# A change to a kernel

A Trainium2 kernel in Tile for eight cores. Each change is traced through the code before it is run; then its result is given, and at the end why.

## The inputs

From the reference program:

~~~python
kernel_name = 'mk_hybrid_d1_jaxref_r8_ff60ff'
~~~

The reference program's inputs, by name, type and shape, before any split over the cores:

~~~text
L0_attn_a_x: bfloat16 [8, 256, 256]
L0_attn_a_q_a_w: bfloat16 [192, 256]
L0_attn_a_q_b_w: bfloat16 [2048, 192]
L0_attn_a_kv_a_w: bfloat16 [128, 256]
L0_attn_a_kv_b_w: bfloat16 [3072, 64]
L0_attn_a_o_w: bfloat16 [256, 2048]
L0_attn_b_wq: bfloat16 [256, 16, 128]
L0_attn_b_wk: bfloat16 [256, 16, 128]
L0_attn_b_wv: bfloat16 [256, 16, 128]
L0_attn_b_wo: bfloat16 [16, 128, 256]
L0_ffn_Wg: bfloat16 [8, 256, 256]
L0_ffn_Wu: bfloat16 [8, 256, 256]
L0_ffn_Wd: bfloat16 [8, 256, 256]
L0_ffn_Wr: bfloat16 [256, 8]
L0_ffn_temperature: bfloat16 [1]
~~~

## The kernel

This version passes the check below.

~~~python
from collections import deque
import numpy as np
import ml_dtypes
from concourse import mybir
import concourse.bass as bass
F = mybir.dt.float32
B = mybir.dt.bfloat16
A = mybir.ActivationFunctionType
O = mybir.AluOpType
E = mybir.EngineType
BF = ml_dtypes.bfloat16
CENTER = 1.0 / np.e
LOWER = 0.5 - np.log(4.0 / 3.0)
def input_shard_spec():
    every = ("core_a", "core_b", "hbm")
    return {"L0_attn_a_x": (every, None, None), "L0_attn_a_o_w": (None, every)}
def _consts():
    ident = np.eye(128, dtype=np.float32)
    perm = np.zeros((128, 384), np.float32)
    for j in range(64):
        perm[j, j] = perm[j, 64 + j] = 1.0
        perm[64 + j, 128 + j] = perm[64 + j, 192 + j] = 1.0
    for i in range(32):
        for base in (256, 320):
            perm[64 + 2 * i + 1, base + 2 * i] = -1.0
            perm[64 + 2 * i, base + 2 * i + 1] = 1.0
    t = np.arange(256, dtype=np.float32)[None, :]
    tha = (1.0 / 10000.0 ** (np.arange(0, 64, 2, dtype=np.float32) / 64)).astype(np.float32)
    anga = tha[(np.arange(128) % 64) // 2][:, None] * t
    thb = np.power(np.float32(10000.0), -np.arange(64, dtype=np.float32) / 64)
    angb = thb[np.arange(128) % 64][:, None] * t
    c0 = np.concatenate([ident, perm], 1).astype(BF)
    c1 = np.concatenate([np.cos(anga), np.sin(anga), np.cos(angb), np.sin(angb), -np.sin(angb)], 1).astype(BF)
    return c0, c1
def kernel(tc, ins, outs):
    nc = tc.nc
    V, S, G, T = nc.vector, nc.scalar, nc.gpsimd, nc.tensor
    out = outs[0]
    c0, c1 = _consts()
    c0d = nc.inline_tensor(c0, name="const_perm")
    c1d = nc.inline_tensor(c1, name="const_rope")
    with tc.sbuf_pool(name="wts", bufs=1) as wp, tc.sbuf_pool(name="acts", bufs=1) as ap_, \
            tc.sbuf_pool(name="work", bufs=4) as wk, tc.sbuf_pool(name="work6", bufs=6) as wk6, tc.sbuf_pool(name="work8", bufs=10) as w8, tc.sbuf_pool(name="work2", bufs=2) as w2p, tc.sbuf_pool(name="small", bufs=4) as sm, tc.psum_pool(name="ps", bufs=8) as pp:
        def ps(shape, dt=F):
            return pp.tile(shape, dt, tag="ps", name="ps")
        def bc(ap, n):
            return ap.unsqueeze(1).to_broadcast([128, n, ap.shape[-1]])
        ow = wp.tile([128, 2, 256], B, name="ow")
        nc.gpsimd.dma_start(out=ow[:], in_=ins["L0_attn_a_o_w"].rearrange("(c p) f -> p c f", p=128))
        kvbv = wp.tile([128, 2, 64], B, name="kvbv")
        pid = nc.gpsimd.partition_id()
        mine_v = ins["L0_attn_a_kv_b_w"].rearrange("(r i j) c -> r j i c", i=2, j=192)[bass.ds(pid, 1), 64:192]
        nc.gpsimd.dma_start(out=kvbv[:], in_=mine_v.rearrange("o j i c -> (o j) i c"))
        x0 = ap_.tile([128, 2, 256], B, name="x0")
        nc.sync.dma_start(out=x0[:], in_=ins["L0_attn_a_x"][0].rearrange("(t p) e -> p t e", p=128))
        C0 = wp.tile([128, 512], B, name="C0")
        nc.scalar.dma_start(out=C0[:], in_=c0d[:, :])
        kva = wp.tile([128, 256], B, name="kva")
        nc.sync.dma_start(out=kva[:], in_=ins["L0_attn_a_kv_a_w"][:, :])
        qa = wp.tile([96, 2, 256], B, name="qa")
        nc.scalar.dma_start(out=qa[:], in_=ins["L0_attn_a_q_a_w"].rearrange("(t p) e -> p t e", p=96))
        kvb = ins["L0_attn_a_kv_b_w"].rearrange("(h j) c -> j h c", j=192)
        bd = wp.tile([128, 16, 128], B, name="bd")
        nc.scalar.dma_start(out=bd[0:64, :, 0:64], in_=kvb[0:64])
        qb = [wp.tile([128, 4, 192], B, name=f"qb{g}") for g in range(4)]
        qbv = ins["L0_attn_a_q_b_w"].rearrange("(h p) r -> p h r", p=128)
        C1 = wp.tile([128, 5, 256], B, name="C1")
        c1v = c1d[:, :].rearrange("p (a t) -> p a t", a=5)
        for g in range(4):
            nc.sync.dma_start(out=qb[g][:], in_=qbv[:, g * 4:(g + 1) * 4, :])
            if g == 0:
                nc.sync.dma_start(out=C1[:, 0:2, :], in_=c1v[:, 0:2, :])
        wr = wp.tile([128, 2, 8], B, name="wr")
        nc.sync.dma_start(out=wr[:], in_=ins["L0_ffn_Wr"].rearrange("(c p) e -> p c e", p=128))
        tmp_t = wp.tile([128, 1], B, name="tmp_t")
        nc.sync.dma_start(out=tmp_t[:], in_=ins["L0_ffn_temperature"][None, :].to_broadcast([128, 1]))
        wg = wp.tile([128, 2, 8, 256], B, name="wg")
        wu = wp.tile([128, 2, 8, 256], B, name="wu")
        wd = wp.tile([128, 2, 8, 256], B, name="wd")
        for e0 in (0, 4):
            for wt, nm in ((wg, "L0_ffn_Wg"), (wu, "L0_ffn_Wu"), (wd, "L0_ffn_Wd")):
                for c in range(2):
                    nc.sync.dma_start(out=wt[:, c, e0:e0 + 4, :],
                                      in_=ins[nm][e0:e0 + 4].rearrange("e (c p) f -> c p e f", p=128)[c])
        nc.sync.dma_start(out=C1[:, 2:5, :], in_=c1v[:, 2:5, :])
        wq = wp.tile([128, 2, 2, 16, 64], B, name="wq")
        wk_ = wp.tile([128, 2, 2, 16, 64], B, name="wk")
        wv = wp.tile([128, 2, 2048], B, name="wv")
        wo = wp.tile([128, 16, 256], B, name="wo")
        for wt, nm in ((wq, "L0_attn_b_wq"), (wk_, "L0_attn_b_wk")):
            src = ins[nm].rearrange("(c p) h (eo d) -> c p eo h d", p=128, eo=2)
            for c in range(2):
                for eo in range(2):
                    nc.sync.dma_start(out=wt[:, c, eo], in_=src[c][:, eo])
        nc.sync.dma_start(out=wv[:], in_=ins["L0_attn_b_wv"].rearrange("(c p) h d -> p c (h d)", p=128))
        nc.sync.dma_start(out=wo[:], in_=ins["L0_attn_b_wo"].rearrange("h p m -> p h m"))
        ident = C0[:, 0:128]
        perm = C0[:, 128:512]
        cosa, sina, cosb = C1[:, 0, :], C1[:, 1, :], C1[:, 2, :]
        sinpm = C1[:, 3:5, :]
        msched = tc.manual_schedule(engines={E.PE, E.Activation, E.DVE, E.Pool})
        msched.__enter__()
        wrm = wp.tile([128, 512], B, name="wrm")
        V.memset(wrm[:], 0.0)
        mhalf = wp.tile([128, 1], F, name="mhalf")
        G.memset(mhalf[:], -0.5)
        V.memset(bd[0:64, :, 64:128], 0.0)
        V.memset(bd[64:128, :, 0:64], 0.0)
        m8c = [wp.tile([128, 8], F, name=f"m8c{i}") for i in range(2)]
        for m in m8c:
            V.memset(m[:], -2.0)
        cbias = wp.tile([128, 1], F, name="cbias")
        V.memset(cbias[:], 0.5 - CENTER)
        dmy = wp.tile([128, 1], F, name="dmy")
        V.memset(dmy[:], 0.0)
        cv = ap_.tile([128, 2, 65], B, name="cv")
        vs = [ap_.tile([128, 16, 129], B, name=f"vs{t}") for t in range(2)]
        wr32 = wp.tile([128, 2, 8], F, name="wr32")
        id32 = wp.tile([128, 128], F, name="id32")
        hrtmp = wp.tile([128, 1], F, name="hrtmp")
        def preload(func):
            S.activation(sm.tile([128, 1], F, name="dmo", tag="dmo")[:], dmy[:], func)
        pw_ = ps([128, 512])
        def warm(n):
            for _ in range(n):
                T.matmul(pw_[:], lhsT=wrm[:, 0:128], rhs=wrm[:], start=True, stop=True)
        bg = deque()
        def tick(n=1):
            for _ in range(n):
                if bg:
                    bg.popleft()()
        def flush():
            while bg:
                tick()
        def ln_ops(xt, xn):
            st = sm.tile([128, 6], F, name="st", tag="st")
            mv = sm.tile([128, 2], F, name="mv", tag="mv")
            rs = sm.tile([128, 1], F, name="rs", tag="rs")
            return [
                lambda: V.bn_stats(st[:], xt),
                lambda: V.bn_aggr(mv[:], st[:]),
                lambda: (V.tensor_scalar(rs[:], mv[:, 1:2], 1e-5, None, op0=O.add),
                         G.tensor_tensor(rs[:], rs[:], mhalf[:], op=O.pow)),
                lambda: V.tensor_scalar(xn[:], xt, mv[:, 0:1], rs[:], op0=O.subtract, op1=O.mult),
            ]
        def lnT(xn, xnT, x32=None):
            pt = ps([128, 2, 128], xn.dtype)
            for c in range(2):
                T.transpose(pt[:, c, :], xn[:, c * 128:(c + 1) * 128], ident if x32 is None else id32[:])
            S.copy(xnT, pt[:])
            if x32 is not None:
                S.copy(x32, pt[:])
        def route_ops(x32, t, wb):
            def tl(nm, n=8):
                return sm.tile([128, n], F, name=nm, tag="r_" + nm)
            th, nd, m1, w0, mx, mr, fb, se = [tl(n) for n in ("th", "nd", "m1", "w0", "mx", "mr", "fb", "se")]
            tt = tl("tt", 16)
            ws, ne, S1 = [tl(n, 1) for n in ("ws", "ne", "S1")]
            w = sm.tile([128, 8], B, name="w", tag="r_w")
            def spread(e0):
                pw = ps([128, 4, 128])
                for j in range(4):
                    T.matmul(pw[:, j, :], lhsT=w[:, e0 + j:e0 + j + 1].to_broadcast([128, 128]), rhs=ident, start=True, stop=True)
                S.copy(wb[:, e0:e0 + 4, :], pw[:])
            def first():
                z = ps([128, 8])
                for c in range(2):
                    T.matmul(z[:], lhsT=x32[:, c, :], rhs=wr32[:, c, :], start=c == 0, stop=c == 1)
                S.activation(th[:], z[:], A.Tanh, scale=hrtmp[:])
            return [
                first,
                lambda: (S.activation(nd[:], th[:], A.Abs, scale=0.5, bias=cbias[:]),
                         V.tensor_scalar(m1[:], th[:], 2.0 * LOWER - 1.0, None, op0=O.is_ge)),
                lambda: (S.activation(tt[:, 0:8], nd[:], A.Tanh, scale=5.0),
                         S.activation(tt[:, 8:16], nd[:], A.Tanh, scale=0.5 / 0.3),
                         V.scalar_tensor_tensor(m1[:], th[:], 0.0, m1[:], op0=O.is_le, op1=O.mult)),
                lambda: V.tensor_scalar(tt[:], tt[:], 1.0, 0.5, op0=O.add, op1=O.mult),
                lambda: V.reciprocal(tt[:], tt[:]),
                lambda: (V.max(mx[:], tt[:, 8:16]),
                         V.scalar_tensor_tensor(w0[:], tt[:, 0:8], 1.0, m1[:], op0=O.subtract, op1=O.mult, accum_out=ws[:])),
                lambda: V.tensor_copy(m8c[t][:, 0:2], mx[:, 0:2]),
                lambda: (V.match_replace(out=mr[:], in_to_replace=m8c[t][:], in_values=tt[:, 8:16], imm_value=1.0),
                         V.tensor_scalar(ne[:], ws[:], 1e-8, None, op0=O.is_lt)),
                lambda: V.tensor_tensor(fb[:], tt[:, 8:16], mr[:], op=O.subtract),
                lambda: V.scalar_tensor_tensor(se[:], fb[:], ne[:], w0[:], op0=O.mult, op1=O.add, accum_out=S1[:]),
                lambda: V.tensor_scalar(S1[:], S1[:], 1e-8, None, op0=O.max),
                lambda: V.reciprocal(S1[:], S1[:]),
                lambda: V.tensor_scalar(w[:], se[:], S1[:], None, op0=O.mult),
            ], (lambda: spread(0), lambda: spread(4))
        def gu(xnT, e, hU, between=lambda: None):
            pg = ps([128, 2, 2, 128])
            for i, wt in enumerate((wg, wu)):
                for f in range(2):
                    for c in range(2):
                        T.matmul(pg[:, i, f, :], lhsT=wt[:, c, e, f * 128:(f + 1) * 128], rhs=xnT[:, c, :], start=c == 0, stop=c == 1)
            sg = wk6.tile([128, 2, 128], B, name="sg", tag="s1")
            S.activation(sg[:], pg[:, 0], A.Silu)
            between()
            V.tensor_tensor(hU[:], pg[:, 1], sg[:], op=O.mult)
        def weigh(en, hT, hU, wb, e):
            en.tensor_tensor(hT[:], hU[:], bc(wb[:, e, :], 2), op=O.mult)
        def down(po, hT, e):
            for f in range(2):
                T.matmul(po[:], lhsT=hT[:, f, :], rhs=wd[:, f, e, :], start=e == 0 and f == 0, stop=e == 7 and f == 1)
        def ffn_plain(xs, xo):
            for t in range(2):
                xn = w2p.tile([128, 256], F, name="xnp", tag="accP0")
                xnT = wk.tile([128, 2, 128], B, name="xnTp", tag="t1")
                x32 = w2p.tile([128, 2, 128], F, name="x32p", tag="accP1")
                wb = wk.tile([128, 8, 128], B, name="wbp", tag="wbp", bufs=1)
                for op in ln_ops(xs[t][:], xn):
                    op()
                lnT(xn, xnT[:], x32[:])
                ops, sp = route_ops(x32, t, wb)
                for op in (*ops, *sp):
                    op()
                po = ps([128, 256])
                for e in range(8):
                    hT = wk.tile([128, 2, 128], B, name="hTp", tag="t2")
                    gu(xnT, e, hT)
                    weigh(V, hT, hT, wb, e)
                    down(po, hT, e)
                V.tensor_tensor(xo[t][:], po[:], xs[t][:], op=O.add)
        def ffn(xs, xo, first, mid, pool_until, lnT1_at, z1_at, s0_at, s1_at, after=None, next_ln=None, fill=0):
            N = 16
            xn = [w2p.tile([128, 256], F, name="xn32", tag="xn32") for _ in range(2)]
            xnT = [w2p.tile([128, 2, 128], B, name="xnT", tag="xnTf") for _ in range(2)]
            x32 = [w2p.tile([128, 2, 128], F, name="x32", tag="x32") for _ in range(2)]
            wb = [w2p.tile([128, 8, 128], B, name="wb", tag="wb") for _ in range(2)]
            hU, hT, po = {}, {}, {}
            first(xn[0])
            lnT(xn[0], xnT[0][:], x32[0][:])
            l1 = ln_ops(xs[1][:], xn[1])
            (r0, s0), (r1, s1) = [route_ops(x32[t], t, wb[t]) for t in range(2)]
            todo_w, todo_d = deque(), deque()
            n = 0
            while n < N or todo_w or todo_d:
                if n == 1:
                    bg.extend(r0)
                if n == lnT1_at:
                    warm(fill)
                    lnT(xn[1], xnT[1][:], x32[1][:])
                if n == z1_at:
                    bg.extend(r1)
                if n == s1_at:
                    flush()
                    for f in s1:
                        f()
                if n == s0_at:
                    for f in s0:
                        f()
                nd = len(todo_d)
                for _ in range(2 if n < 12 else 3):
                    if not todo_w or n <= (s0_at if todo_w[0] < 8 else s1_at - 1):
                        break
                    m = todo_w.popleft()
                    hT[m] = wk.tile([128, 2, 128], B, name="hT", tag="s3")
                    weigh(G if m % 2 == 0 and m < pool_until else V, hT[m], hU.pop(m), wb[m // 8], m % 8)
                    todo_d.append(m)
                mid(n, l1)
                if n < N:
                    hU[n] = w8.tile([128, 2, 128], B, name="hU", tag="s2")
                    todo_w.append(n)
                    gu(xnT[n // 8], n % 8, hU[n], lambda: tick(1))
                    if n == N - 1 and after is not None:
                        preload(after)
                for _ in range(min(2 if n < 12 else 3, nd)):
                    m = todo_d.popleft()
                    t, e = divmod(m, 8)
                    if e == 0:
                        po[t] = ps([128, 256])
                    down(po[t], hT.pop(m), e)
                    if e == 7:
                        V.tensor_tensor(xo[t][:], po[t][:], xs[t][:], op=O.add)
                        if t == 0 and next_ln is not None:
                            bg.extendleft(([*next_ln[:3], *[lambda: None] * 2, next_ln[3]])[::-1])
                            tick(2)
                    tick(1)
                tick(2)
                n += 1
            flush()
        warm(6)
        xnA = [w2p.tile([128, 256], B, name="xnb", tag="xnb") for t in range(2)]
        la, lb = [ln_ops(x0[:, t, :], xnA[t]) for t in range(2)]
        la[0](); lb[0](); la[1](); lb[1](); la[2](); lb[2]()
        V.tensor_copy(bd[64:128, :, 64:128], ident[64:128, 64:128].unsqueeze(1).to_broadcast([64, 16, 64]))
        la[3](); lb[3]()
        G.memset(cv[:, :, 64:65], 1.0)
        for t in range(2):
            G.memset(vs[t][:, :, 128:129], 1.0)
        qaT = wp.tile([128, 2, 256], B, name="qaT")
        kw = wp.tile([128, 2, 384], B, name="kw")
        for c in range(2):
            pk = ps([128, 384])
            T.matmul(pk[:], lhsT=kva[:, c * 128:(c + 1) * 128], rhs=perm, start=True, stop=True)
            S.copy(kw[:, c, :], pk[:])
        pt = ps([128, 2, 192], B)
        for c in range(2):
            for t in range(2):
                T.transpose(pt[:, c, t * 96:(t + 1) * 96], qa[:, t, c * 128:(c + 1) * 128], ident[0:96, 0:96])
        S.copy(qaT[:, :, 0:192], pt[:])
        S.copy(qaT[:, :, 192:256], pt[:, :, 128:192])
        wvo = wp.tile([128, 8, 256], B, name="wvo")
        def prep_wvo():
            po = ps([128, 2, 256], B)
            for i in range(2):
                for c in range(2):
                    T.transpose(po[:, i, c * 128:(c + 1) * 128], ow[:, c, i * 128:(i + 1) * 128], ident)
            owT = wp.tile([128, 2, 256], B, name="owT")
            V.tensor_copy(owT[:], po[:])
            yield
            pw = ps([128, 256])
            for i in range(2):
                T.matmul(pw[64 * i:64 * i + 64, :], lhsT=kvbv[:, i, :], rhs=owT[:, i, :], start=True, stop=True)
            wm = wp.tile([128, 256], B, name="wm")
            S.copy(wm[:], pw[:])
            with tc.collective(replica_groups=[list(range(8))], shared_outs=[wvo[:]], sems=1) as cc:
                cc.remote_dma_broadcast_einops(wvo[:], wm[:], remote_sem=cc.sems[0], repeat="R p f -> S p R f")
                cc.wait_inc(cc.sems[0], 16, acquire=[wvo[:]])
            yield
        share = prep_wvo()
        next(share)
        xnTa = ap_.tile([128, 2, 256], B, name="xnTa")
        for t in range(2):
            lnT(xnA[t], xnTa[:, :, t * 128:(t + 1) * 128])
        w2a = [wp.tile([128, 2, 4, 64], B, name=f"w2a{g}") for g in range(4)]
        w2b = [wp.tile([128, 4, 64], B, name=f"w2b{g}") for g in range(4)]
        def w2prep(*gs):
            for g in gs:
                pa = ps([128, 4, 2, 64])
                for j in range(4):
                    T.matmul(pa[:, j], lhsT=qb[g][:, j, 0:128], rhs=bd[:, 4 * g + j, :], start=True, stop=True)
                S.copy(w2a[g][:].rearrange("p k h d -> p h k d"), pa[:])
            for g in gs:
                pb = ps([128, 4, 64])
                for j in range(4):
                    for k in range(2):
                        T.matmul(pb[64 * k:64 * k + 64, j], lhsT=qb[g][:, j, 128:192], rhs=bd[:, 4 * g + j, 64 * k:64 * k + 64], start=True, stop=True)
                V.tensor_copy(w2b[g][:], pb[:])
        pq = ps([128, 2, 256])
        for m in range(2):
            for c in range(2):
                T.matmul(pq[:, m, :], lhsT=qaT[:, c, m * 128:(m + 1) * 128], rhs=xnTa[:, c, :], start=c == 0, stop=c == 1)
        xq = ap_.tile([128, 2, 256], B, name="xq")
        S.copy(xq[:], pq[:])
        w2prep(0)
        next(share)
        pkk = ps([128, 2, 256])
        pkc = ps([128, 512])
        for m in range(2):
            for c in range(2):
                T.matmul(pkk[:, m, :], lhsT=kw[:, c, (m + 1) * 128:(m + 2) * 128], rhs=xnTa[:, c, :], start=c == 0, stop=c == 1)
        for c in range(2):
            T.matmul(pkc[:, 0:256], lhsT=kw[:, c, 0:128], rhs=xnTa[:, c, :], start=c == 0, stop=c == 1)
        for t in range(2):
            for c in range(2):
                T.matmul(pkc[:, 256 + t * 64:256 + (t + 1) * 64], lhsT=xnTa[:, c, t * 128:(t + 1) * 128], rhs=kw[:, c, 0:64], start=c == 0, stop=c == 1)
        kc = ap_.tile([128, 256], B, name="kc")
        k1 = ap_.tile([128, 256], B, name="k1")
        k2 = ap_.tile([128, 256], B, name="k2")
        kt_ = ap_.tile([128, 4, 256], B, name="kt")
        V.tensor_tensor(kt_[:, 0:2, :], pkk[:], bc(cosa, 2), op=O.mult)
        V.tensor_tensor(kt_[:, 2:4, :], pkk[:], bc(sina, 2), op=O.mult)
        S.copy(kc[:], pkc[:, 0:256])
        S.copy(cv[:, :, 0:64], pkc[:, 256:384].rearrange("p (t c) -> p t c", t=2))
        V.tensor_tensor(k1[:], kt_[:, 0, :], kt_[:, 3, :], op=O.add)
        V.tensor_tensor(k2[:], kt_[:, 2, :], kt_[:, 1, :], op=O.subtract)
        pta, on, oTa, ptb, onb, oTb = [], [], [], [], [], []
        def alloc_a():
            pta[:] = [[ap_.tile([128, 2, 2, 128], B, name=f"pta{t}_{i}", tag=f"pt{8 * t + i}") for i in range(8)] for t in range(2)]
            on[:] = [ap_.tile([128, 16, 64], B, name=f"ona{t}", tag=f"on{t}") for t in range(2)]
            oTa[:] = [ap_.tile([128, 8, 128], B, name=f"oTa{t}", tag=f"oT{t}") for t in range(2)]
        def alloc_b():
            ptb[:] = [[ap_.tile([128, 2, 128 * (t + 1)], B, name=f"ptb{t}_{i}", tag=f"pt{8 * t + i}") for i in range(8)] for t in range(2)]
            onb[:] = [ap_.tile([128, 16, 128], B, name=f"onb{t}", tag=f"on{t}") for t in range(2)]
            oTb[:] = [ap_.tile([128, 16, 128], B, name=f"oTb{t}", tag=f"oT{t}") for t in range(2)]
        alloc_a()
        recA = ap_.tile([128, 2, 16], F, name="recA")
        qs = {}
        def a_q(*gs):
            pcr = {g: (ps([128, 2, 256]), ps([128, 2, 256])) for g in gs}
            for g in gs:
                pc, pr = pcr[g]
                for j in range(2):
                    T.matmul(pc[:, j], lhsT=w2a[g][:, 0, 2 * j:2 * j + 2, :], rhs=xq[:, 0, :], start=j == 0, stop=False)
                    T.matmul(pr[:, j], lhsT=w2a[g][:, 1, 2 * j:2 * j + 2, :], rhs=xq[:, 0, :], start=j == 0, stop=False)
            for g in gs:
                pc, pr = pcr[g]
                for j in range(2):
                    T.matmul(pc[:, j], lhsT=w2b[g][0:64, 2 * j:2 * j + 2, :], rhs=xq[0:64, 1, :], start=False, stop=j == 1)
                    T.matmul(pr[:, j], lhsT=w2b[g][64:128, 2 * j:2 * j + 2, :], rhs=xq[64:128, 1, :], start=False, stop=j == 1)
                qc = wk.tile([128, 2, 256], B, name="qc", tag="t1")
                q1 = wk.tile([128, 2, 256], B, name="q1", tag="t2")
                q2 = wk.tile([128, 2, 256], B, name="q2", tag="t3")
                S.copy(qc[:], pc[:])
                V.tensor_tensor(q1[:], pr[:], bc(cosa, 2), op=O.mult)
                V.tensor_tensor(q2[:], pr[:], bc(sina, 2), op=O.mult)
                qs[g] = (qc, q1, q2)
        def a_pt(t, h, kt):
            return pta[t][2 * (h // 4) + h % 2][:, (h % 4) // 2, kt, :]
        def a_s(t, j):
            sc = [ps([128, 2, 2, 128]) for _ in range(2)]
            for a in range(2):
                for k in range(2):
                    for n, (kk, qq) in enumerate(zip((kc, k1, k2), qs[j])):
                        for h in range(2):
                            r = slice(64 * h, 64 * h + 64)
                            T.matmul(sc[h][:, a, k, :], lhsT=kk[r, k * 128:(k + 1) * 128], rhs=qq[r, a, t * 128:(t + 1) * 128], start=n == 0, stop=n == 2)
            for h in range(2):
                S.activation(pta[t][2 * j + h][:], sc[h][:], A.Exp)
        def a_av(t, j):
            po = ps([128, 4, 65])
            for i in range(4):
                for k in range(2):
                    T.matmul(po[:, i, :], lhsT=a_pt(t, 4 * j + i, k), rhs=cv[:, k, :], start=k == 0, stop=k == 1)
            rc = recA[:, t, 4 * j:4 * j + 4]
            V.reciprocal(rc, po[:, :, 64])
            V.tensor_tensor(on[t][:, 4 * j:4 * j + 4, :], po[:, :, 0:64], rc.unsqueeze(2).to_broadcast([128, 4, 64]), op=O.mult)
        def a_T(t, p0, np_):
            pt = ps([128, np_, 128], B)
            for j in range(np_):
                p = p0 + j
                T.transpose(pt[:, j, :], on[t][:, 2 * p:2 * p + 2, :], ident)
            (V.tensor_copy if t == 0 else S.copy)(oTa[t][:, p0:p0 + np_, :], pt[:])
        po_a = {}
        def a_o(t, p0, np_, xin, xo):
            if p0 == 0:
                po_a[t] = ps([128, 256])
            for p in range(p0, p0 + np_):
                T.matmul(po_a[t][:], lhsT=oTa[t][:, p, :], rhs=wvo[:, p, :], start=p == 0, stop=p == 7)
            if p0 + np_ == 8:
                V.tensor_tensor(xo[:], po_a[t][:], xin, op=O.add)
        def xt(nm, dt=F):
            return [ap_.tile([128, 256], dt, name=f"{nm}_{t}") for t in range(2)]
        x1, x2, x3, mine = xt("x1"), xt("x2"), xt("x3"), xt("mine", B)
        def a_to(t, j):
            a_o(t, 2 * j, 2, x0[:, t, :], x1[t])
        w2prep(1)
        a_q(0)
        w2prep(2, 3)
        a_q(1)
        a_s(0, 0)
        a_q(2)
        a_s(0, 1)
        a_av(0, 0)
        a_q(3)
        a_s(0, 2)
        a_av(0, 1)
        a_T(0, 0, 2)
        a_s(0, 3)
        a_s(1, 0)
        a_av(0, 2)
        a_T(0, 2, 2)
        a_av(0, 3)
        a_to(0, 0)
        V.tensor_copy(id32[:], ident)
        V.tensor_copy(wr32[:], wr[:])
        V.reciprocal(hrtmp[:], tmp_t[:])
        V.tensor_scalar(hrtmp[:], hrtmp[:], 0.5, None, op0=O.mult)
        a_s(1, 1)
        a_T(0, 4, 2)
        a_T(0, 6, 2)
        a_s(1, 2)
        a_to(0, 1)
        a_av(1, 0)
        a_to(0, 2)
        a_s(1, 3)
        preload(A.Silu)
        a_to(0, 3)
        a_T(1, 0, 2)
        def first1(xn):
            ops = ln_ops(x1[0][:], xn)
            for f in ops[:3]:
                f()
            a_av(1, 1)
            warm(3)
            ops[3]()
            a_av(1, 2)
            a_T(1, 2, 2)
            warm(1)
        cnt = wp.tile([128, 4], F, name="cnt")
        ones = wp.tile([128, 1], F, name="ones")
        V.memset(ones[:], 1.0)
        flag = wp.tile([1, 1], mybir.dt.int32, name="flag")
        def in_range(i, r):
            n = r.shape[1]
            ge = sm.tile([128, 32], F, name="ge", tag="ge")
            V.tensor_scalar(ge[:, 0:n], r, 1e-20, None, op0=O.is_ge)
            V.scalar_tensor_tensor(ge[:, 0:n], r, 1e20, ge[:, 0:n], op0=O.is_le, op1=O.mult, accum_out=cnt[:, i:i + 1])
        def find_flag():
            pf = ps([128, 1])
            for i in range(3):
                T.matmul(pf[0:1, :], lhsT=cnt[:, i:i + 1], rhs=ones[:], start=i == 0, stop=i == 2)
            V.tensor_scalar(flag[:], pf[0:1, :], 8191.5, None, op0=O.is_lt)
        xnB = [w2p.tile([128, 256], B, name="xnb", tag="xnb") for t in range(2)]
        xnTb = [ap_.tile([128, 2, 128], B, name=f"xnTb{t}") for t in range(2)]
        def mid1(n, l1):
            if n == 0:
                a_to(1, 0)
                a_av(1, 3)
                a_T(1, 4, 2)
            if n == 1:
                a_to(1, 1)
                a_T(1, 6, 2)
                a_to(1, 2)
            if n == 2:
                a_to(1, 3)
                for f in l1[:3]:
                    f()
            if n == 3:
                l1[3]()
            if n == 16:
                in_range(0, recA[:].rearrange("p a b -> p (a b)"))
            if n == 16:
                flush()
                lnT(xnB[0], xnTb[0][:])
            if n in (16, 17):
                b_step(n - 16)
        alloc_b()
        recB = ap_.tile([128, 2, 16], F, name="recB")
        qk2 = [ap_.tile([128, 2, 2, 2, 256], B, name=f"qk{i}", tag=f"big{i}") for i in range(4)]
        qk = [qk2[p // 2][:, p % 2] for p in range(8)]
        def b_qk(p, t, pool_add):
            ts = slice(t * 128, (t + 1) * 128)
            pe = ps([128, 2, 2, 128])
            for i, wt in enumerate((wq, wk_)):
                for eo in range(2):
                    for c in range(2):
                        T.matmul(pe[:, i, eo, :], lhsT=wt[:, c, eo, 2 * p:2 * p + 2, :], rhs=xnTb[t][:, c, :], start=c == 0, stop=c == 1)
            qe = wk.tile([128, 4, 128], B, name="qe", tag="t1")
            ca = wk.tile([128, 2, 2, 128], B, name="ca", tag="t2")
            sb_ = wk.tile([128, 2, 2, 128], B, name="sb_", tag="t3")
            S.copy(qe[:], pe[:].rearrange("p a b t -> p (a b) t"))
            def mul():
                V.tensor_tensor(ca[:].rearrange("p a b t -> p (a b) t"), qe[:], bc(cosb[:, ts], 4), op=O.mult)
                V.tensor_tensor(sb_[:], qe[:].rearrange("p (a b) t -> p a b t", a=2), sinpm[:, :, ts].unsqueeze(1).to_broadcast([128, 2, 2, 128]), op=O.mult)
            def add():
                (G if pool_add else V).tensor_tensor(qk[p][:, :, :, ts], ca[:], sb_[:, :, ::-1, :], op=O.add)
            return mul, add
        def b_v(t, g):
            pv = ps([128, 512])
            for c in range(2):
                T.matmul(pv[:], lhsT=xnTb[t][:, c, :], rhs=wv[:, c, g * 512:(g + 1) * 512], start=c == 0, stop=c == 1)
            S.copy(vs[t][:, 4 * g:4 * g + 4, 0:128], pv[:].rearrange("p (h d) -> p h d", h=4))
        def b_pt(t, h, kt):
            return ptb[t][2 * (h // 4) + h % 2][:, (h % 4) // 2, kt * 128:(kt + 1) * 128]
        def b_s(t, j):
            sc = [ps([128, 2, t + 1, 128]) for _ in range(2)]
            for a in range(2):
                for kt in range(t + 1):
                    for eo in range(2):
                        for h in range(2):
                            r = slice(64 * h, 64 * h + 64)
                            T.matmul(sc[h][:, a, kt, :], lhsT=qk[2 * j + a][r, 1, eo, kt * 128:(kt + 1) * 128],
                                     rhs=qk[2 * j + a][r, 0, eo, t * 128:(t + 1) * 128], start=eo == 0, stop=eo == 1)
            for h in range(2):
                pt = ptb[t][2 * j + h]
                S.activation(pt[:], sc[h][:].rearrange("p a k q -> p a (k q)"), A.Exp, scale=1.0 / 128.0)
                dg = pt[:, :, t * 128:(t + 1) * 128]
                G.affine_select(dg, dg, pattern=[[0, 2], [1, 128]], compare_op=O.is_ge, fill=0.0, base=0, channel_multiplier=-1)
        def b_av(t, p):
            po = ps([128, 2, 129])
            for i in range(2):
                for kt in range(t + 1):
                    T.matmul(po[:, i, :], lhsT=b_pt(t, 2 * p + i, kt), rhs=vs[kt][:, 2 * p + i, :], start=kt == 0, stop=kt == t)
            rc = recB[:, t, 2 * p:2 * p + 2]
            V.reciprocal(rc, po[:, :, 128])
            return lambda: V.tensor_tensor(onb[t][:, 2 * p:2 * p + 2, :], po[:, :, 0:128], rc.unsqueeze(2).to_broadcast([128, 2, 128]), op=O.mult)
        def b_T(t, h0, nh):
            pT = ps([128, nh, 128], B)
            for j in range(nh):
                T.transpose(pT[:, j, :], onb[t][:, h0 + j, :], ident)
            S.copy(oTb[t][:, h0:h0 + nh, :], pT[:])
        po_b = {}
        def b_o(t, h0, nh):
            if h0 == 0:
                po_b[t] = ps([128, 256])
            for h in range(h0, h0 + nh):
                T.matmul(po_b[t][:], lhsT=oTb[t][:, h, :], rhs=wo[:, h, :], start=h == 0, stop=h == 15)
            if h0 + nh == 16:
                V.tensor_tensor(x3[t][:], po_b[t][:], x2[t][:], op=O.add)
        adds = deque()
        def b_step(n):
            late = []
            if n == 6:
                flush()
                lnT(xnB[1], xnTb[1][:])
            if n < 16:
                mul, add = b_qk(n % 8, n // 8, n % 2 == 0)
            for t in range(2):
                m = n - 8 * t
                if 4 <= m <= 10 and m % 2 == 0:
                    b_s(t, (m - 4) // 2)
                if 6 <= m <= 13:
                    late.append(b_av(t, m - 6))
                if m in (9, 11, 13, 14):
                    b_T(t, 4 * ((m - 8) // 2), 4)
                if m in (10, 12, 14, 15):
                    b_o(t, 4 * ((m - 9) // 2), 4)
            if n < 16 and n % 2 == 1:
                b_v(n // 8, (n % 8) // 2)
            tick(1)
            if adds:
                adds.popleft()()
            if n < 16:
                mul()
                adds.append(add)
            for f in late:
                f()
            tick(1)
        ffn(x1, x2, first1, mid1, 14, 7, 7, 8, 13, A.Exp, ln_ops(x2[0][:], xnB[0]))
        bg.extend(ln_ops(x2[1][:], xnB[1]))
        for n in range(2, 17):
            b_step(n)
        def first2(xn):
            ops = ln_ops(x3[0][:], xn)
            for f in ops[:3]:
                f()
            b_step(17)
            ops[3]()
            b_step(18)
            preload(A.Silu)
            b_step(19)
        def mid2(n, l1):
            if n < 5:
                b_step(20 + n)
            if n == 2:
                in_range(1, recB[:, 0, :])
            if n == 4:
                for f in l1[:3]:
                    f()
            if n == 5:
                l1[3]()
            if n == 6:
                in_range(2, recB[:, 1, :])
            if n == 9:
                find_flag()
        def softmax_T(sc, dst, t, scale, causal):
            sf = w2p.tile([128, 256], F, name="sf", tag="es")
            V.tensor_scalar(sf[:], sc, scale, None, op0=O.mult)
            if causal:
                G.affine_select(sf[:], sf[:], pattern=[[-1, 256]], compare_op=O.is_ge, fill=-1e30, base=t * 128, channel_multiplier=1)
            nm = sm.tile([128, 1], F, name="nm", tag="st")
            V.tensor_reduce(nm[:], sf[:], axis=mybir.AxisListType.X, op=O.max)
            V.tensor_scalar(nm[:], nm[:], -1.0, None, op0=O.mult)
            pe = w2p.tile([128, 256], B, name="pe", tag="xnb")
            S.activation(pe[:], sf[:], A.Exp, bias=nm[:])
            for k in range(2):
                if dst(k) is not None:
                    pt = ps([128, 128], B)
                    T.transpose(pt[:], pe[:, k * 128:(k + 1) * 128], ident)
                    V.tensor_copy(dst(k), pt[:])
        def with_max():
            alloc_a()
            for h16 in range(16):
                j, a, h = h16 // 4, (h16 % 4) // 2, h16 % 2
                if h16 % 4 == 0:
                    a_q(j)
                r = slice(64 * h, 64 * h + 64)
                for t in range(2):
                    sc = ps([128, 256])
                    for n, (kk, qq) in enumerate(zip((kc, k1, k2), qs[j])):
                        T.matmul(sc[:], lhsT=qq[r, a, t * 128:(t + 1) * 128], rhs=kk[r, :], start=n == 0, stop=n == 2)
                    softmax_T(sc[:], lambda k: a_pt(t, h16, k), t, 1.0, False)
            for t in range(2):
                for j in range(4):
                    a_av(t, j)
                a_T(t, 0, 4)
                a_T(t, 4, 4)
                for j in range(4):
                    a_to(t, j)
            ffn_plain(x1, x2)
            alloc_b()
            xnB = [w2p.tile([128, 256], B, name="xnb", tag="xnb") for t in range(2)]
            for t in range(2):
                for op in ln_ops(x2[t][:], xnB[t]):
                    op()
                lnT(xnB[t], xnTb[t][:])
                for p in range(8):
                    mul, add = b_qk(p, t, False)
                    mul()
                    add()
                for g in range(4):
                    b_v(t, g)
            for h in range(16):
                p, r = h // 2, slice(64 * (h % 2), 64 * (h % 2) + 64)
                for t in range(2):
                    ts = slice(t * 128, (t + 1) * 128)
                    sc = ps([128, 256])
                    for eo in range(2):
                        T.matmul(sc[:], lhsT=qk[p][r, 0, eo, ts], rhs=qk[p][r, 1, eo, :], start=eo == 0, stop=eo == 1)
                    softmax_T(sc[:], lambda k: b_pt(t, h, k) if k <= t else None, t, 1.0 / 128.0, True)
            for t in range(2):
                for p in range(8):
                    b_av(t, p)()
                b_T(t, 0, 8)
                b_T(t, 8, 8)
                b_o(t, 0, 8)
                b_o(t, 8, 8)
        ffn(x3, mine, first2, mid2, 8, 8, 8, 6, 13, fill=2)
        msched.__exit__(None, None, None)
        rv = nc.values_load(flag[0:1, 0:1], engines=[E.PE, E.Activation, E.DVE, E.Pool, E.SP], min_val=0, max_val=1)
        with tc.If(rv != 0, preferred_fallthrough_block=False):
            with tc.For_i(0, 1, iteration_sync="reg_based"):
                with_max()
                ffn_plain(x3, mine)
        every = [ap_.tile([128, 8, 256], B, name=f"every{t}", tag=f"big{t}") for t in range(2)]
        parts = [(0, slice(0, 128)), (1, slice(0, 64)), (1, slice(64, 128))]
        with tc.collective(replica_groups=[list(range(8))], shared_outs=[every[0][:], every[1][:]], sems=3) as cc:
            for i, (t, p) in enumerate(parts):
                cc.remote_dma_broadcast_einops(every[t][p], mine[t][p], remote_sem=cc.sems[i], repeat="R p f -> S p R f")
            for i, (t, p) in enumerate(parts):
                cc.wait_inc(cc.sems[i], 16, acquire=[every[t][p]])
        for t, p in parts:
            nc.sync.dma_start(out=out.rearrange("r (t p) e -> t p r e", p=128)[t][p], in_=every[t][p])
~~~

## The check

Each version is built for the chip and then run in the instruction-level simulator with its race detector on. The run must end, and the outputs must be finite and agree with the reference within bounds. A version can fail by a data race, a semaphore race, a deadlock, NaN or inf, wrong values, a read of memory that it has not written, or a refusal by the build. The simulator fills memory that was never written with NaN and refuses most reads of bytes that still belong to an earlier tile. Tile gives a tile its slot at its first write; tiles of one tag take their slots in the order in which the code first writes them, while other ready work may be reordered; a deadlock over slots is found when the kernel is built. The race detector takes semaphore waits and drains, with what follows from them, as order. Queue order serves between TensorE's matmuls and transposes, except in the row-tile case below; on another engine it does not order a compute instruction's write after an earlier compute instruction's read, whatever the distance. It also counts as data races, when nothing orders them, two engines on one PSUM bank and 32-partition quadrant, reads included; two matmuls from different row tiles of one tiling mode into one bank and quadrant; and two Pool instructions in which different Q7 cores both read or both write the same 16 partitions, the cores being counted from each operand's start partition. A wait on an engine's compute instruction covers its earlier compute instructions. Most reads of SBUF or PSUM bytes last written under another tensor's name are refused, padding included.

## Change 1, to the kernel above

~~~diff
--- before.py
+++ after.py
@@ -221,7 +221,7 @@
                     weigh(V, hT, hT, wb, e)
                     down(po, hT, e)
                 V.tensor_tensor(xo[t][:], po[:], xs[t][:], op=O.add)
-        def ffn(xs, xo, first, mid, pool_until, lnT1_at, z1_at, s0_at, s1_at, after=None, next_ln=None, fill=0):
+        def ffn(xs, xo, first, mid, pool_until, lnT1_at, z1_at, s0_at, s1_at, after=None, next_ln=None, fill=0, per=lambda n: 0 if n == 6 else 2 if n < 12 else 3):
             N = 16
             xn = [w2p.tile([128, 256], F, name="xn32", tag="xn32") for _ in range(2)]
             xnT = [w2p.tile([128, 2, 128], B, name="xnT", tag="xnTf") for _ in range(2)]
@@ -250,8 +250,8 @@
                     for f in s0:
                         f()
                 nd = len(todo_d)
-                for _ in range(2 if n < 12 else 3):
-                    if not todo_w or n <= (s0_at if todo_w[0] < 8 else s1_at - 1):
+                for _ in range(per(n)):
+                    if not todo_w or n < (s0_at if todo_w[0] < 8 else s1_at):
                         break
                     m = todo_w.popleft()
                     hT[m] = wk.tile([128, 2, 128], B, name="hT", tag="s3")
@@ -264,7 +264,7 @@
                     gu(xnT[n // 8], n % 8, hU[n], lambda: tick(1))
                     if n == N - 1 and after is not None:
                         preload(after)
-                for _ in range(min(2 if n < 12 else 3, nd)):
+                for _ in range(min(per(n), nd)):
                     m = todo_d.popleft()
                     t, e = divmod(m, 8)
                     if e == 0:
@@ -510,12 +510,13 @@
             if n == 3:
                 l1[3]()
             if n == 16:
-                in_range(0, recA[:].rearrange("p a b -> p (a b)"))
-            if n == 16:
                 flush()
                 lnT(xnB[0], xnTb[0][:])
-            if n in (16, 17):
-                b_step(n - 16)
+            if n >= 16:
+                b_step(next(steps))
+            if n == 17:
+                in_range(0, recA[:].rearrange("p a b -> p (a b)"))
+        steps = iter(range(25))
         alloc_b()
         recB = ap_.tile([128, 2, 16], F, name="recB")
         qk2 = [ap_.tile([128, 2, 2, 2, 256], B, name=f"qk{i}", tag=f"big{i}") for i in range(4)]
@@ -608,9 +609,9 @@
             for f in late:
                 f()
             tick(1)
-        ffn(x1, x2, first1, mid1, 14, 7, 7, 8, 13, A.Exp, ln_ops(x2[0][:], xnB[0]))
+        ffn(x1, x2, first1, mid1, 12, 7, 8, 8, 13, A.Exp, ln_ops(x2[0][:], xnB[0]), per=lambda n: 4 if n < 11 else 2)
         bg.extend(ln_ops(x2[1][:], xnB[1]))
-        for n in range(2, 17):
+        for n in range(next(steps), 17):
             b_step(n)
         def first2(xn):
             ops = ln_ops(x3[0][:], xn)
~~~

### Trace

1. The hunks, in order.
   - Signature: a new callable `per`, default 0 at n = 6, 2 below 12, 3 after. No buffer is touched.
   - Weigh loop: trip count becomes `per(n)`, and the gate becomes `n < s0_at` or `n < s1_at`. It touches `hT` (pool `wk`, tag `s3`, 4 slots), `hU` (tag `s2`, 10 slots) and `wb`.
   - Down loop: count becomes `min(per(n), nd)`. It touches `po` (PSUM tag `ps`, 8 slots).
   - `mid1`: `b_step(next(steps))` for n >= 16, and `in_range(0, ...)` moves to n = 17, after the step. It touches `cnt[:, 0:1]`, `recA` and tag `ge`.
   - First ffn call: `pool_until` 14 to 12, `z1_at` 7 to 8, `per` 4 below n = 11, then 2. The following loop starts at `next(steps)`.

2. Does the second ffn change under the default `per`? It has `s0_at` 6 and `s1_at` 13. The old gate `n <= 6` first let m < 8 through at n = 7. The new gate opens at n = 6, but `per(6)` is 0 and `todo_d` is empty there, so work again starts at n = 7. For m >= 8, `n <= 12` and `n < 13` agree. From n = 7 the counts are 2 and 3 as before, so its trace is the same instruction for instruction.

3. First ffn by hand (`s0_at` 8, `s1_at` 13).
   - n = 0..7: eight `hU` tiles, no weighing.
   - n = 8: nd = 0; weigh 0,1,2,3; gu(8); no down.
   - n = 9: nd = 4; weigh 4,5,6,7; gu(9); down 0..3.
   - n = 10: m = 8 is stopped by `n < 13`; gu(10); down 4..7 and the add into `x2[0]`.
   - n = 11, 12: only gu.
   - n = 13: flush, `s1`, weigh 8,9; nd = 0.
   - n = 14: weigh 10,11; down 8,9.
   - n = 15: weigh 12,13; down 10,11.
   - n = 16: weigh 14,15; down 12,13.
   - n = 17: down 14,15 and the add into `x2[1]`.
   The loop condition fails at n = 18. Every m is weighed once and put down in order, so `start=e == 0 and f == 0` and `stop=e == 7 and f == 1` fall on the right matmuls.

4. At n = 8 weighing now happens in the same trip as the spread. Is `wb[0]` written first? `if n == s0_at: for f in s0: f()` stands above the weigh loop, so the Act copies into `wb` come earlier in code and Tile derives the read-after-write wait. The spread needs `w` from `r0`: 13 operations queued at n = 1. Each trip gives one tick inside gu and two at the end; n = 1..5 gives 15 ticks. The last of `r0` is emitted at n = 5, before the spread.

5. Slots of tag `s3`: do five or more live `hT` tiles lock up? At n = 8 tiles 0..3 take all four slots. At n = 9 `weigh(...)` for 4..7 precedes `down` of 0..3 in the code, so each must wait for a release that stands later. The engine queues in n = 9 under the manual schedule are:
   - Pool: weigh 4 (waits down 0), weigh 6 (waits down 2).
   - DVE: weigh 5 (waits down 1), weigh 7 (waits down 3), any ticked DVE work, then the gu(9) multiply.
   - PE: gu(9) matmuls, then down 0, 1, 2, 3.
   - Act: silu(9).
   A cycle requires PE to need something behind weigh 5 or 7 on DVE. The gu(9) matmuls read `xnT[1]`, produced by `lnT` at n = 7, and weights. Down 0..3 read `hT` 0..3, weighed at n = 8. Neither is behind DVE's blocked entries, so downs 0..3 complete, slots free, and 4..7 follow in order.

6. Can PSUM slots close that cycle instead? gu(9) needs a `pg` slot and down(0) a slot for `po[0]`. One slot stays with `pw_`, which `warm(fill)` in the second ffn still uses. Others in flight are pg(8), the two spread tiles and `z` of `r1`. pg(8) is released by a DVE multiply queued before weigh 5; the spreads and `z` by Act copies and a Tanh queued before silu(9). Even all together that is pw_, pg(8), two spreads, z, pg(9), po[0]: seven of eight. At n = 10, gu(10) takes one more and nothing on PE waits on its own later work: pg(9)'s multiply follows weigh 7, which needs only down 3, already ahead of gu(10) on PE. No cycle.

7. `hU` slots: ten tiles 0..9 fit without release; hU[10] is written by gu(10), after weigh 0..7 are all emitted. At n = 13 live tiles are 8..12 plus one. No exhaustion. `sg` has six slots and each is consumed in its own gu.

8. `z1_at` 8: is `r1` done before `s1`? `lnT(xn[1], ..., x32[1])` ran at n = 7, and `bg.extend(r1)` follows at n = 8. Ticks: 3 at n = 8, 7 at n = 9, then one in gu(10) and one each after down 4 and down 5 make 13. `flush()` at n = 13 would catch any remainder. Tags `r_*` hold four slots for two users.

9. `next_ln` at n = 10: `extendleft` follows the `x2[0]` add, so `bn_stats` reads finished data. Six entries: tick(2), tick(1), tick(2) consume five, and gu(11) emits the fourth real operation, writing `xnB[0]`. Its tag `xnb` was last held by `xnA`, whose transposes are long past. `lnT(xnB[0], ...)` at n = 16 therefore has its source.

10. `mid1` runs at n = 16 and 17 exactly: b_step(0) and b_step(1). `steps` is bound before `ffn` is called, so the closure resolves. The later `range(next(steps), 17)` is range(2, 17), which repeats and skips nothing. b_step(1) is emitted at n = 17 before down 14,15; it needs `xnTb[0]`, `wq`, `wk_`, `wv`, not `x2[1]`. `bg.extend(ln_ops(x2[1]...))` still follows the ffn, and `flush` plus `lnT(xnB[1])` is at n = 6 of b_step.

11. Does `in_range(0, ...)` still run, with good inputs? n = 17 is reached because `todo_d` holds 14,15. `recA` was filled by the `a_av` calls ending at n = 0 of this ffn; `cnt[:, 0:1]` is written long before `find_flag` at n = 9 of the second ffn. `with_max` rewrites `recA` only afterwards.

12. `pool_until` 12 only moves m = 12 from Pool to DVE. Operands are bf16 SBUF tiles on all 128 partitions, legal on both engines. Pool weighs start at partition 0 with the same core split, and the multiply itself is unchanged. Bank conflicts: each `ps` tile holds its own bank, and the Trainium skill's PSUM page says matmul writes land in issue order, so accumulation into `po` holds.

13. Weighing: no value changes, only order. The riskiest new access is weigh 4..7 writing `hT` slots before the downs of 0..3 stand in the code. It closes because PE's `gu` and `down` of n = 9 depend on nothing queued behind those writes, with `todo_d` popped in the same order as slots are handed out. Remaining doubt is how the builder resolves four simultaneous slot waits. The forecast is a pass.

Verdict before the run: it passes the check (chance of passing: 87 in 100).

### Result

The version passed the check.

## Why change 1 passed

A near version deadlocked:

~~~text
concourse.bass_interp.DeadlockException: Deadlock detected!
Tile hU_1078 (needed by I-1091, InstTensorTensor from kernel.py::239) is waiting for a slot of tag 's2' of pool 'work8' (bufs=10); all of that tag's slots are held by hU_1000, hU_1024, hU_1041, hU_1060, hU_901, hU_922, hU_942, hU_956, hU_969, hU_982.
If the tiles on a line above must be live at the same time, raise bufs= for their tag or give some of them another tag.
Core 0, ins I-1092, InstTensorTensor from kernel.py::228 deadlocked waiting for instruction I-1091, InstTensorTensor from kernel.py::239 to start in instruction I-1092
[cut]
~~~

From that version to this one (the hunks that bear on the fault; 3 others are left out):

~~~diff
--- before.py
+++ after.py
@@ -188,44 +188,4 @@
                 lambda: V.tensor_scalar(w[:], se[:], S1[:], None, op0=O.mult),
             ], (lambda: spread(0), lambda: spread(4))
-        def route_both(x32, wb):
-            def tl(nm, *n):
-                return sm.tile([128, *n], F, name=nm, tag="b_" + nm, bufs=1)
-            th, nd, m1, w0, mx, mr, fb, se = [tl(n, 2, 8) for n in ("th", "nd", "m1", "w0", "mx", "mr", "fb", "se")]
-            tt = tl("tt", 2, 2, 8)
-            ws, ne, S1 = [tl(n, 2) for n in ("ws", "ne", "S1")]
-            w = sm.tile([128, 2, 8], B, name="w", tag="b_w", bufs=1)
-            def spread(t, e0):
-                pw = ps([128, 4, 128])
-                for j in range(4):
-                    T.matmul(pw[:, j, :], lhsT=w[:, t, e0 + j:e0 + j + 1].to_broadcast([128, 128]), rhs=ident, start=True, stop=True)
-                S.copy(wb[t][:, e0:e0 + 4, :], pw[:])
-            def first():
-                z = ps([128, 2, 8])
-                for t in range(2):
-                    for c in range(2):
-                        T.matmul(z[:, t, :], lhsT=x32[t][:, c, :], rhs=wr32[:, c, :], start=c == 0, stop=c == 1)
-                S.activation(th[:], z[:], A.Tanh, scale=hrtmp[:])
-            def both(f):
-                return lambda: (f(0), f(1))
-            return [
-                first,
-                lambda: (S.activation(nd[:], th[:], A.Abs, scale=0.5, bias=cbias[:]),
-                         V.tensor_scalar(m1[:], th[:], 2.0 * LOWER - 1.0, None, op0=O.is_ge)),
-                lambda: (S.activation(tt[:, 0], nd[:], A.Tanh, scale=5.0),
-                         S.activation(tt[:, 1], nd[:], A.Tanh, scale=0.5 / 0.3),
-                         V.scalar_tensor_tensor(m1[:], th[:], 0.0, m1[:], op0=O.is_le, op1=O.mult)),
-                lambda: V.tensor_scalar(tt[:], tt[:], 1.0, 0.5, op0=O.add, op1=O.mult),
-                lambda: V.reciprocal(tt[:], tt[:]),
-                both(lambda t: V.max(mx[:, t, :], tt[:, 1, t, :])),
-                both(lambda t: V.scalar_tensor_tensor(w0[:, t, :], tt[:, 0, t, :], 1.0, m1[:, t, :], op0=O.subtract, op1=O.mult, accum_out=ws[:, t:t + 1])),
-                both(lambda t: V.tensor_copy(m8c[t][:, 0:2], mx[:, t, 0:2])),
-                both(lambda t: V.match_replace(out=mr[:, t, :], in_to_replace=m8c[t][:], in_values=tt[:, 1, t, :], imm_value=1.0)),
-                lambda: (V.tensor_scalar(ne[:], ws[:], 1e-8, None, op0=O.is_lt),
-                         V.tensor_tensor(fb[:], tt[:, 1], mr[:], op=O.subtract)),
-                both(lambda t: V.scalar_tensor_tensor(se[:, t, :], fb[:, t, :], ne[:, t:t + 1], w0[:, t, :], op0=O.mult, op1=O.add, accum_out=S1[:, t:t + 1])),
-                lambda: V.tensor_scalar(S1[:], S1[:], 1e-8, None, op0=O.max),
-                lambda: V.reciprocal(S1[:], S1[:]),
-                lambda: V.tensor_tensor(w[:], se[:], S1[:].unsqueeze(2).to_broadcast([128, 2, 8]), op=O.mult),
-            ], [(lambda t=t: spread(t, 0), lambda t=t: spread(t, 4)) for t in (0, 1)]
         def gu(xnT, e, hU, between=lambda: None):
             pg = ps([128, 2, 2, 128])
@@ -272,9 +232,5 @@
             lnT(xn[0], xnT[0][:], x32[0][:])
             l1 = ln_ops(xs[1][:], xn[1])
-            if joint:
-                r1, (s0, s1) = route_both(x32, wb)
-                r0 = []
-            else:
-                (r0, s0), (r1, s1) = [route_ops(x32[t], t, wb[t]) for t in range(2)]
+            (r0, s0), (r1, s1) = [route_ops(x32[t], t, wb[t]) for t in range(2)]
             todo_w, todo_d = deque(), deque()
             n = 0
@@ -287,16 +243,14 @@
                 if n == z1_at:
                     bg.extend(r1)
-                if n == s0_at:
-                    if joint:
-                        flush()
-                    for f in s0:
-                        f()
                 if n == s1_at:
                     flush()
                     for f in s1:
                         f()
+                if n == s0_at:
+                    for f in s0:
+                        f()
                 nd = len(todo_d)
-                for _ in range(2 if n < 12 else 3):
-                    if not todo_w or n <= (s0_at if todo_w[0] < 8 else s1_at - 1):
+                for _ in range(per(n)):
+                    if not todo_w or n < (s0_at if todo_w[0] < 8 else s1_at):
                         break
                     m = todo_w.popleft()
@@ -655,7 +610,7 @@
                 f()
             tick(1)
-        ffn(x1, x2, first1, mid1, 16, 6, 6, 12, 13, A.Exp, ln_ops(x2[0][:], xnB[0]), joint=True)
+        ffn(x1, x2, first1, mid1, 12, 7, 8, 8, 13, A.Exp, ln_ops(x2[0][:], xnB[0]), per=lambda n: 4 if n < 11 else 2)
         bg.extend(ln_ops(x2[1][:], xnB[1]))
-        for n in range(2, 17):
+        for n in range(next(steps), 17):
             b_step(n)
         def first2(xn):
~~~

The easiest place to break was the ten `hU` slots of tag `s2`. Weighing frees them, and weighing needs `wb`, hence the routing's last DVE operation, the one that writes `w`.

In the near version `s0_at` is 12, so `n <= s0_at` holds every weigh back until n = 13. `joint=True` queues 14 routing operations at n = 6. Trips 6 to 9 tick 12 of them, and the tick inside gu(10) the 13th. The multiply writing `hU[10]` (I-1091) is then emitted, and the `w` multiply (I-1092) after it. All ten slots hold `hU[0]` to `hU[9]`, so I-1091 waits. I-1092 stands behind it on DVE, so `w`, `wb` and the first weigh never come. The message names this pair; the identification with `hU[10]` and `w` comes from the code and the line numbers.

Here `bg.extend(r0)` at n = 1 puts the 13th operation, `w`, at n = 5. With `s0_at` 8, the gate `n < (s0_at if todo_w[0] < 8 else s1_at)` and `per` 4 emit weighs 0 to 7 at n = 8 and 9, before gu(10) asks for an eleventh slot.

The deciding rule, from the code and message: under the manual schedule, an instruction must not wait for a slot when the release of every slot of its tag lies behind it on its engine or needs something queued behind it there.

On a chip. No chip run of this version is shown, and a pass in the simulator leaves that open.

The trace in hindsight. The forecast was right. Step 7 decided it: "hU[10] is written by gu(10), after weigh 0..7 are all emitted"; step 4 adds that `r0` ends at n = 5. Recounted: 13 operations at three ticks a trip from n = 1 end at n = 5; the `ps` list in step 6 has seven tiles; `r1` gets 3 + 7 + 3 ticks. Step 13 ranks the `hT` slots as the riskiest access, whereas the near version broke on `hU`, which step 7 had closed. The pass settles step 13's doubt: the four waits on tag `s3` resolve in the build.

To carry over. When a change moves the gate that starts the consumers of a slotted tile, count the tiles written before the first consumer, and check that nothing the consumer needs is queued on the same engine behind the write that asks for one slot too many.
